# A change to a kernel

A Trainium2 kernel in raw Bass. Each change is traced through the code before it is run; then its result is given, and at the end why.

## The inputs

From the reference program:

~~~python
kernel_name = 'mk_seq_postln_d2_jaxref_r8_0b02cb'
~~~

The reference program's inputs, by name, type and shape:

~~~text
L0_attn_x: float32 [32, 256, 128]
L0_attn_W_in: float32 [256, 128]
L0_attn_conv_w: float32 [128, 4]
L0_attn_conv_b: float32 [128]
L0_attn_W_dt: float32 [128, 128]
L0_attn_b_dt: float32 [128]
L0_attn_A_log: float32 [128, 16]
L0_attn_Bp: float32 [128, 16]
L0_attn_Cp: float32 [128, 16]
L0_attn_Dp: float32 [128]
L0_attn_W_out: float32 [128, 128]
L0_ffn_w1_w: float32 [512, 128]
L0_ffn_w1_s: float32 [512]
L0_ffn_w2_w: float32 [512, 128]
L0_ffn_w2_s: float32 [512]
L0_ffn_h1_w: float32 [512, 512]
L0_ffn_h1_s: float32 [512]
L0_ffn_h2_w: float32 [512, 512]
L0_ffn_h2_s: float32 [512]
L0_ffn_w3_w: float32 [128, 512]
L0_ffn_w3_s: float32 [128]
L1_attn_Wq: float32 [128, 1024]
L1_attn_Wk: float32 [128, 1024]
L1_attn_Wv: float32 [128, 1024]
L1_attn_W_pre_th: float32 [16, 16]
L1_attn_W_post_th: float32 [16, 16]
L1_attn_mem_k: float32 [16, 4, 64]
L1_attn_mem_v: float32 [16, 4, 64]
L1_attn_head_scale_params: float32 [1, 16, 1, 1]
L1_attn_Wg: float32 [128, 1024]
L1_attn_bg: float32 [1024]
L1_attn_Wo: float32 [1024, 128]
L1_ffn_w1_w: float32 [512, 128]
L1_ffn_w1_s: float32 [512]
L1_ffn_w2_w: float32 [512, 128]
L1_ffn_w2_s: float32 [512]
L1_ffn_h1_w: float32 [512, 512]
L1_ffn_h1_s: float32 [512]
L1_ffn_h2_w: float32 [512, 512]
L1_ffn_h2_s: float32 [512]
L1_ffn_w3_w: float32 [128, 512]
L1_ffn_w3_s: float32 [128]
~~~

## The kernel

This version passes the check below. Parts that the changes do not touch are left out, as marked.

~~~python
from contextlib import ExitStack
import numpy as np
import concourse.bass as bass
from concourse import mybir
F32 = mybir.dt.float32
ALU = mybir.AluOpType
ACT = mybir.ActivationFunctionType
AXIS = mybir.AxisListType
P = 128
SEQS, SEQ = 32, 256
STATES, TAPS = 16, 4
HID = 512
HC = HID // P
HEADS, DH, MEM, TOPK = 16, 64, 4, 64
INNER = HEADS * DH
IC = INNER // P
KEYS = MEM + SEQ
# ... lines 18 to 21 left out
LN_EPS = 1e-5
# ... lines 23 to 26 left out
EXP_LN, SILU, GELU = "natural_log_exp_and_others", "silu_and_others", "gelu_and_others"
def seen_by(group):
    return MEM + QG * (group + 1)
class Room:
    def __init__(self, nc, ctx):
        self.nc, self.ctx = nc, ctx
    def sem(self, name):
        return self.ctx.enter_context(self.nc.semaphore(name))
    def sems(self, name, n):
        return [self.sem(f"{name}{i}") for i in range(n)]
    def sb(self, name, shape):
        return self.ctx.enter_context(self.nc.sbuf_tensor(name, shape, F32))
    def sbs(self, name, shape, n):
        return [self.sb(f"{name}{i}", shape) for i in range(n)]
class Root:
    STEPS = 4
    def __init__(self, sems, name):
        self.logged = sems.sem(name + "_logged")
        self.guessed = sems.sem(name + "_guessed")
        self.stepped = sems.sem(name + "_stepped")
    def act_guess(self, act, k, v, y, t):
        act.activation(t, v, ACT.Ln).then_inc(self.logged, 1)
        act.wait_ge(self.logged, k + 1)
        act.activation(y, t, ACT.Exp, scale=-0.5).then_inc(self.guessed, 1)
    def pool_step(self, pool, k, v, y, t):
        pool.wait_ge(self.guessed, k + 1)
        pool.tensor_tensor(t, y, y, ALU.mult).then_inc(self.stepped, 1)
        pool.wait_ge(self.stepped, 4 * k + 1)
        pool.tensor_tensor(t, t, v, ALU.mult).then_inc(self.stepped, 1)
        pool.wait_ge(self.stepped, 4 * k + 2)
        pool.tensor_scalar(t, t, -0.5, 1.5, ALU.mult, ALU.add).then_inc(self.stepped, 1)
# ... lines 58 to 81 stand in the diff
        k += self.base
        dve.wait_ge(self.averaged, k + 1)
        dve.tensor_tensor(self.cen[:], r, bank[:, 0:SEQ], ALU.subtract).then_inc(self.centred, 1)
    def act_square(self, act, k):
        k += self.base
        act.wait_ge(self.centred, k + 1)
        act.activation(self.sq[:], self.cen[:], ACT.Square).then_inc(self.squared, 1)
    def pe_var(self, pe, k, bank):
        k += self.base
        pe.wait_ge(self.squared, k + 1)
        pe.matmul(bank[:, 0:1], self.sq[:, 0:P], self.meanmat[:, 0:1], start=True, stop=True)
        pe.matmul(bank[:, 1:2], self.sq[:, P:2 * P], self.meanmat[:, 0:1], start=True, stop=True).then_inc(self.varied, 1)
    def dve_lift(self, dve, k, bank):
        k += self.base
        dve.wait_ge(self.varied, k + 1)
        dve.tensor_scalar(self.var[:], bank[:, 0:2], LN_EPS, None, ALU.add).then_inc(self.lifted, 1)
    def act_root(self, act, k):
        k += self.base
        act.wait_ge(self.lifted, k + 1)
        self.root.act_guess(act, k, self.var[:], self.rs[:], self.t[:])
    def pool_root(self, pool, k):
        k += self.base
        self.root.pool_step(pool, k, self.var[:], self.rs[:], self.t[:])
    def pe_spread(self, pe, k, bank):
        k += self.base
        pe.wait_ge(self.root.stepped, Root.STEPS * (k + 1))
        for t in range(2):
            last = pe.matmul(bank[:, t * P:(t + 1) * P], self.rs[:, t:t + 1].to_broadcast([P, P]), self.ident[:],
                             start=True, stop=True)
        last.then_inc(self.spread, 1)
    def dve_finish(self, dve, k, bank, result):
        k += self.base
# ... lines 114 to 139 stand in the diff
        self.w = {k: room.sb(f"w_{self.name}{k}", shape) for k, shape in shapes.items()}
    def hidden(self, room):
        self.a, self.b = room.sb(f"{self.name}_a", [P, HC, SEQ]), room.sb(f"{self.name}_b", [P, HC, SEQ])
    def load(self, queue, d, sem):
        for k, t in self.w.items():
            queue.dma_start(t[:], d[self.name + k]).then_inc(sem, 16)
    def scale(self, k, m):
        return self.w["s"][:, k * HC + m:k * HC + m + 1]
    def pe_in(self, pe, layer, half, x, made):
        o = self.banks[layer][half]
        for m in range(2):
            c = (2 * half + m) * P
            last = pe.matmul(o[:, m * SEQ:(m + 1) * SEQ], self.w[layer][:, c:c + P], x, start=True, stop=True)
        last.then_inc(made, 1)
    def pe_w1(self, pe, half, x):
        self.pe_in(pe, "w1", half, x, self.w1_made)
    def act_silu(self, act, k, half):
# ... lines 157 to 163 left out
    def pe_w2(self, pe, half, x):
        self.pe_in(pe, "w2", half, x, self.w2_made)
    def dve_gate(self, dve, k, half):
# ... lines 167 to 175 left out
    def pe_hidden(self, pe, layer, m, src, made, ready=None):
# ... lines 177 to 184 left out
    def pe_h1(self, pe, k, m):
        k += self.base
        self.pe_hidden(pe, "h1", m, self.a, self.h1_made, (self.gated, 2 * k) if m == 0 else None)
    def act_h1(self, act, k, half):
# ... lines 189 to 195 left out
    def pe_h2(self, pe, k, m):
        k += self.base
        self.pe_hidden(pe, "h2", m, self.b, self.h2_made, (self.h1_kept, 2 * k) if m == 0 else None)
    def act_h2(self, act, k, half):
# ... lines 200 to 205 left out
        last.then_inc(self.h2_kept, 1)
    def pe_w3(self, pe, k):
        k += self.base
        o = self.banks["w3"][0]
        for c in range(HC):
            if c % 2 == 0:
                pe.wait_ge(self.h2_kept, 2 * k + c // 2 + 1)
            last = pe.matmul(o[:, 0:SEQ], self.w["w3"][:, c, :], self.a[:, c, :], start=c == 0, stop=c == HC - 1)
        last.then_inc(self.w3_made, 1)
    def dve_add(self, dve, k, x, r):
        k += self.base
# ... lines 217 to 222 stand in the diff
        self.d = d
        self.bank = [ctx.enter_context(nc.psum_tensor(f"bank{i}", [P, 512], F32)) for i in range(8)]
        self.x_mid = nc.dram_tensor("x_mid", [P, SEQS * SEQ], F32).ap()
        self.weights0_in, self.weights1_in = room.sem("weights0_in"), room.sem("weights1_in")
        self.ident, self.meanmat = room.sb("w_ident", [P, P]), room.sb("w_meanmat", [P, P])
        self.wq, self.wk, self.wv, self.wg = (room.sb(n, [P, INNER]) for n in ("w_wq", "w_wk", "w_wv", "w_wg"))
        self.wo = room.sb("w_wo", [P, IC, P])
        self.esel = room.sb("w_esel", [P, IC, HEADS])
        self.mask = room.sb("w_mask", [P, QG])
# ... lines 232 to 240 stand in the diff
    def load_block1(self, queue):
        parts = {"wq": self.wq, "wk": self.wk, "wv": self.wv, "wg": self.wg, "wo": self.wo, "esel": self.esel,
                 "mask": self.mask, "hv": self.hv, "mk": self.mk}
        for name, t in parts.items():
            queue.dma_start(t[:], self.d[name]).then_inc(self.weights1_in, 16)
        self.f1.load(queue, self.d, self.weights1_in)
    WEIGHTS1 = 16 * (9 + 6)
# ... lines 248 to 306 stand in the diff
        pe.wait_ge(tapped, TAPS)
# ... lines 308 to 384 stand in the diff
                act.wait_ge(delta_made, b + 1)
            if j >= ND:
# ... lines 387 to 545 stand in the diff
    scalar(nc.scalar)
    vector(nc.vector)
    gpsimd(nc.gpsimd)
    sync(nc.sync)
def attention_phase(nc, sh, ctx, out):
    d, bank, ident = sh.d, sh.bank, sh.ident
# ... lines 552 to 557 stand in the diff
    def width(g):
        return seen_by(g | 1)
    ROW = [sum(width(k) for k in range(g)) for g in range(GROUPS + 1)]
# ... lines 561 to 571 left out
    sq = room.sbs("sq", [P, 512], 2)
# ... lines 573 to 580 left out
    NXB = 3
    xb = room.sbs("xb", [P, MEM + SEQ], NXB)
    E = room.sbs("E", [P, KEYS], 4)
    W = room.sbs("W", [P, KEYS], 2)
# ... lines 585 to 594 left out
    x_loaded, y_out = sems.sems("xb_loaded", NXB), sems.sems("y_out", 2)
# ... lines 596 to 623 left out
    def seq(b):
        return 0 <= b < SEQS
# ... lines 626 to 661 left out
    def tensor(pe):
# ... lines 663 to 791 left out
        for p in range(PERIODS):
            f, r, a = p, p - 1, p - 2
            for t in range(BEATS):
# ... lines 795 to 833 left out
                if t == 25 and seq(a):
                    for half in range(2):
                        pe.wait_ge(f1.silu_made, 2 * (f1.base + a) + half + 1)
# ... lines 837 to 841 left out
                if 35 <= t < 39 and seq(a):
                    f1.pe_h2(pe, a, t - 35)
                if t == 41 and seq(a):
                    f1.pe_w3(pe, a)
                if 40 <= t < 48 and seq(f):
                    score(f, 1, 2 * (t - 40))
                if t == 43 and seq(a):
                    pe.wait_ge(f1.added, f1.base + a + 1)
                    nd.pe_mean(pe, BACK[1], r3[:])
                if t == 45 and seq(a):
                    nd.pe_var(pe, a, BACK[1])
                if t == 48 and seq(a):
                    nd.pe_spread(pe, a, BACK[1])
                if t in (50, 51, 53, 54, 56, 57) and seq(r):
                    n = (50, 51, 53, 54, 56, 57).index(t)
                    if n == 0 and seq(a):
                        pe.wait_ge(nd.normed, nd.base + a + 1)
# ... lines 859 to 863 left out
    def scalar(act):
# ... lines 865 to 944 left out
        def g_keep(b, c2):
            act.wait_ge(g_made, IC // 2 * b + c2 + 1)
            for c in range(2):
                cc = 2 * c2 + c
                last = act.activation(gate[:, cc, :], FRONT[c2 % 2][:, c * SEQ:(c + 1) * SEQ], ACT.Tanh,
                                      bias=hh[:, IC + cc:IC + cc + 1], scale=0.5)
# ... lines 951 to 1040 left out
        for half in range(2):
# ... lines 1042 to 1261 left out
        sh = Shared(nc, ctx, d)
# ... lines 1263 to 1266 left out
def lay_out(i):
    a = {}
    as_is = lambda x: np.ascontiguousarray(np.asarray(x))
# ... lines 1270 to 1276 stand in the diff
    by_chunk = lambda x: np.asarray(x).reshape(-1, P).T
    for b in (0, 1):
        f = lambda n: np.asarray(i[f"L{b}_ffn_{n}"])
# ... lines 1280 to 1287 stand in the diff
    a["wo"] = as_is(g("Wo").reshape(IC, P, P).transpose(1, 0, 2))
    a["preT"], a["postT"] = as_is(g("W_pre_th").T), as_is(g("W_post_th").T)
    mk = g("mem_k").reshape(HEADS * MEM, DH)
    a["mk"] = np.concatenate([mk, mk], 1)
    a["mem_v"] = as_is(g("mem_v").transpose(1, 0, 2).reshape(MEM, INNER))
    scale = np.broadcast_to(g("head_scale_params").reshape(HEADS, 1), (HEADS, DH))
# ... lines 1294 to 1299 stand in the diff
        esel[DH:, c, 2 * c + 1] = 1.0
    a["esel"] = esel
    query = np.arange(P)[:, None] // HEADS
# ... lines 1303 to 1316 left out
~~~

## The check

Each version is built for the chip and then run in the instruction-level simulator with its race detector on. The run must end, and the outputs must be finite and agree with the reference within bounds. A version can fail by a data race, a semaphore race, a deadlock, NaN or inf, wrong values, a read of memory that it has not written, or a refusal by the build. The simulator fills memory that was never written with NaN and refuses most reads of bytes that still belong to an earlier tile.

## Change 1, to the kernel above

~~~diff
--- before.py
+++ after.py
@@ -58,24 +58,14 @@
         pool.wait_ge(self.stepped, 4 * k + 3)
         pool.tensor_tensor(y, y, t, ALU.mult).then_inc(self.stepped, 1)
 class Norm:
-    def __init__(self, room, sems, name, meanmat, ident, after=None):
+    def __init__(self, room, sems, name, meanmat, ident, after):
         self.cen, self.sq = room.sb(name + "_cen", [P, SEQ]), room.sb(name + "_sq", [P, SEQ])
         self.var, self.rs, self.t = (room.sb(f"{name}_{n}", [P, 2]) for n in ("var", "rs", "t"))
         self.meanmat, self.ident = meanmat, ident
-        self.base = 0
-        if after:
-            self.base = SEQS
-            self.averaged, self.centred, self.squared, self.varied = after.averaged, after.centred, after.squared, after.varied
-            self.lifted, self.spread, self.normed, self.root = after.lifted, after.spread, after.normed, after.root
-            return
-        self.averaged = sems.sem(name + "_averaged")
-        self.centred = sems.sem(name + "_centred")
-        self.squared = sems.sem(name + "_squared")
-        self.varied = sems.sem(name + "_varied")
-        self.lifted = sems.sem(name + "_lifted")
-        self.spread = sems.sem(name + "_spread")
-        self.normed = sems.sem(name + "_normed")
-        self.root = Root(sems, name)
+        self.base = SEQS
+        self.averaged, self.spread = sems.sem(name + "_averaged"), sems.sem(name + "_spread")
+        self.centred, self.squared, self.varied = after.centred, after.squared, after.varied
+        self.lifted, self.normed, self.root = after.lifted, after.normed, after.root
     def pe_mean(self, pe, bank, r):
         pe.matmul(bank[:, 0:SEQ], self.meanmat[:], r, start=True, stop=True).then_inc(self.averaged, 1)
     def dve_centre(self, dve, k, bank, r):
@@ -114,26 +104,14 @@
         dve.wait_ge(self.spread, k + 1)
         dve.tensor_tensor(result, self.cen[:], bank[:, 0:SEQ], ALU.mult).then_inc(self.normed, 1)
 class Ffn:
-    def __init__(self, room, sems, name, banks, after=None):
+    def __init__(self, room, sems, name, banks):
         self.name = name
         self.banks = banks
-        self.base = 0
-        if after:
-            self.base = SEQS
-            self.w1_made, self.silu_made, self.w2_made, self.gated = after.w1_made, after.silu_made, after.w2_made, after.gated
-            self.h1_made, self.h1_kept, self.h2_made, self.h2_kept = after.h1_made, after.h1_kept, after.h2_made, after.h2_kept
-            self.w3_made, self.added = after.w3_made, after.added
-            return
-        self.w1_made = sems.sem(name + "_w1_made")
-        self.silu_made = sems.sem(name + "_silu_made")
-        self.w2_made = sems.sem(name + "_w2_made")
-        self.gated = sems.sem(name + "_gated")
-        self.h1_made = sems.sem(name + "_h1_made")
-        self.h1_kept = sems.sem(name + "_h1_kept")
-        self.h2_made = sems.sem(name + "_h2_made")
-        self.h2_kept = sems.sem(name + "_h2_kept")
-        self.w3_made = sems.sem(name + "_w3_made")
-        self.added = sems.sem(name + "_added")
+        self.base = SEQS
+        self.w3_made, self.added = sems.sem(name + "_w3_made"), sems.sem(name + "_added")
+    def follow(self, before):
+        self.w1_made, self.silu_made, self.w2_made, self.gated = before.w1_made, before.silu_made, before.w2_made, before.gated
+        self.h1_made, self.h1_kept, self.h2_made, self.h2_kept = before.h1_made, before.h1_kept, before.h2_made, before.h2_kept
     def weigh(self, room):
         shapes = {"w1": [P, HID], "w2": [P, HID], "h1": [P, HC, HID], "h2": [P, HC, HID], "w3": [P, HC, P],
                   "s": [P, 4 * HC + 1]}
@@ -217,6 +195,122 @@
         dve.wait_ge(self.w3_made, k + 1)
         dve.scalar_tensor_tensor(out=r, in0=self.banks["w3"][0][:, 0:SEQ], scalar=self.w["s"][:, 4 * HC:4 * HC + 1], in1=x,
                                  op0=ALU.mult, op1=ALU.add).then_inc(self.added, 1)
+class WideNorm:
+    def __init__(self, room, sems, name, bank, meanmat):
+        self.bank, self.meanmat = bank, meanmat
+        self.sq, self.var, self.rs, self.t = (room.sb(f"{name}_{n}", [P, SEQ]) for n in ("sq", "var", "rs", "t"))
+        self.centred = sems.sem(name + "_centred")
+        self.squared = sems.sem(name + "_squared")
+        self.varied = sems.sem(name + "_varied")
+        self.lifted = sems.sem(name + "_lifted")
+        self.normed = sems.sem(name + "_normed")
+        self.root = Root(sems, name)
+    def act_square(self, act, k):
+        act.wait_ge(self.centred, k + 1)
+        act.activation(self.sq[:], self.bank[:, 0:SEQ], ACT.Square).then_inc(self.squared, 1)
+    def pe_var(self, pe, k):
+        pe.wait_ge(self.squared, k + 1)
+        pe.matmul(self.bank[:, SEQ:2 * SEQ], self.meanmat[:], self.sq[:], start=True, stop=True).then_inc(self.varied, 1)
+    def dve_lift(self, dve, k):
+        dve.wait_ge(self.varied, k + 1)
+        dve.tensor_scalar(self.var[:], self.bank[:, SEQ:2 * SEQ], LN_EPS, None, ALU.add).then_inc(self.lifted, 1)
+    def act_log(self, act, k):
+        act.wait_ge(self.lifted, k + 1)
+        act.activation(self.t[:], self.var[:], ACT.Ln).then_inc(self.root.logged, 1)
+    def act_guess(self, act, k):
+        act.wait_ge(self.root.logged, k + 1)
+        act.activation(self.rs[:], self.t[:], ACT.Exp, scale=-0.5).then_inc(self.root.guessed, 1)
+    def pool_root(self, pool, k):
+        self.root.pool_step(pool, k, self.var[:], self.rs[:], self.t[:])
+    def dve_finish(self, dve, k, result):
+        dve.wait_ge(self.root.stepped, Root.STEPS * (k + 1))
+        dve.tensor_tensor(result, self.bank[:, 0:SEQ], self.rs[:], ALU.mult).then_inc(self.normed, 1)
+class Feed:
+    def __init__(self, room, sems, banks):
+        self.A, self.B, self.C, self.D, self.E = banks
+        shapes = {"w1": [P, HID], "w2": [P, HID], "h1": [P, HC, HID], "h2": [P, HC, HID], "w3": [P, HID], "rows": [P, 4, HID],
+                  "s3": [P, 1]}
+        self.w = {k: room.sb("w_f0" + k, shape) for k, shape in shapes.items()}
+        self.w3c, self.cen3 = room.sb("w3c", [P, HC, P]), room.sb("cen3", [P, P])
+        self.a, self.b, self.c = (room.sb(f"f0_{n}", [P, HC, SEQ]) for n in ("a", "b", "c"))
+        self.scaled = sems.sem("f0_scaled")
+        self.w1_made, self.silu_made = sems.sem("f0_w1_made"), sems.sem("f0_silu_made")
+        self.w2_made, self.gated = sems.sem("f0_w2_made"), sems.sem("f0_gated")
+        self.h1_made, self.h1_kept = sems.sem("f0_h1_made"), sems.sem("f0_h1_kept")
+        self.h2_made, self.h2_kept = sems.sem("f0_h2_made"), sems.sem("f0_h2_kept")
+    LOADS = 7
+    def load(self, queue, d, sem):
+        for k, t in self.w.items():
+            queue.dma_start(t[:], d["f0" + k]).then_inc(sem, 16)
+    def pool_scale(self, pool):
+        rows = self.w["rows"]
+        for n, k in enumerate(("w1", "w2")):
+            pool.tensor_tensor(self.w[k][:], self.w[k][:], rows[:, n, :], ALU.mult).then_inc(self.scaled, 1)
+        for n, k in enumerate(("h1", "h2")):
+            by_out = rows[:, 2 + n, :].unsqueeze(1).to_broadcast([P, HC, HID])
+            pool.tensor_tensor(self.w[k][:], self.w[k][:], by_out, ALU.mult).then_inc(self.scaled, 1)
+    def pe_in(self, pe, layer, half, o, x, made):
+        for m in range(2):
+            c = (2 * half + m) * P
+            last = pe.matmul(o[:, m * SEQ:(m + 1) * SEQ], self.w[layer][:, c:c + P], x, start=True, stop=True)
+        last.then_inc(made, 1)
+    def pe_w1(self, pe, n, half, x):
+        if n and half == 0:
+            pe.wait_ge(self.gated, 2 * n)
+        if n and half:
+            pe.wait_ge(self.h1_kept, 2 * n - 1)
+        self.pe_in(pe, "w1", half, (self.C, self.D)[half], x, self.w1_made)
+    def act_silu(self, act, n, half):
+        act.wait_ge(self.w1_made, 2 * n + half + 1)
+        if n and half == 0:
+            act.wait_ge(self.h1_made, 2 * n)
+        o = (self.C, self.D)[half]
+        act.activation(self.a[:, 2 * half:2 * half + 2, :].rearrange("p c t -> p (c t)"), o[:], ACT.Silu).then_inc(self.silu_made, 1)
+    def pe_w2(self, pe, n, half, x):
+        if n and half == 0:
+            pe.wait_ge(self.h1_kept, 2 * n)
+        if half:
+            pe.wait_ge(self.silu_made, 2 * n + 1)
+        self.pe_in(pe, "w2", half, (self.E, self.C)[half], x, self.w2_made)
+    def dve_gate(self, dve, n, half):
+        dve.wait_ge(self.silu_made, 2 * n + half + 1)
+        dve.wait_ge(self.w2_made, 2 * n + half + 1)
+        view = self.a[:, 2 * half:2 * half + 2, :].rearrange("p c t -> p (c t)")
+        dve.tensor_tensor(view, (self.E, self.C)[half][:], view, ALU.mult).then_inc(self.gated, 1)
+    def pe_hidden(self, pe, layer, m, o, src, made):
+        for c in range(HC):
+            last = pe.matmul(o[:, (m % 2) * SEQ:(m % 2 + 1) * SEQ], self.w[layer][:, c, m * P:(m + 1) * P], src[:, c, :],
+                             start=c == 0, stop=c == HC - 1)
+        if m % 2:
+            last.then_inc(made, 1)
+    def pe_h1(self, pe, n, m):
+        if m == 0:
+            pe.wait_ge(self.silu_made, 2 * n + 2)
+            pe.wait_ge(self.gated, 2 * n + 2)
+        self.pe_hidden(pe, "h1", m, (self.D, self.E)[m // 2], self.a, self.h1_made)
+    def act_h1(self, act, n, half):
+        act.wait_ge(self.h1_made, 2 * n + half + 1)
+        if n and half == 0:
+            act.wait_ge(self.h2_made, 2 * n)
+        view = self.b[:, 2 * half:2 * half + 2, :].rearrange("p c t -> p (c t)")
+        act.activation(view, (self.D, self.E)[half][:], ACT.Gelu).then_inc(self.h1_kept, 1)
+    def pe_h2(self, pe, n, m):
+        if m == 0:
+            pe.wait_ge(self.h1_kept, 2 * n + 2)
+            if n:
+                pe.wait_ge(self.h2_kept, 2 * n)
+        self.pe_hidden(pe, "h2", m, (self.A, self.B)[m // 2], self.b, self.h2_made)
+    def act_h2(self, act, n, half, read):
+        act.wait_ge(self.h2_made, 2 * n + half + 1)
+        if n and half == 0:
+            act.wait_ge(read, n)
+        view = self.c[:, 2 * half:2 * half + 2, :].rearrange("p c t -> p (c t)")
+        act.activation(view, (self.A, self.B)[half][:], ACT.Gelu).then_inc(self.h2_kept, 1)
+    def pe_w3(self, pe, n, o):
+        for c in range(HC):
+            if c % 2 == 0:
+                pe.wait_ge(self.h2_kept, 2 * n + c // 2 + 1)
+            pe.matmul(o[:, 0:SEQ], self.w3c[:, c, :], self.c[:, c, :], start=c == 0, stop=False)
 class Shared:
     def __init__(self, nc, ctx, d):
         room = self.room = Room(nc, ctx)
@@ -232,9 +326,7 @@
         self.hv = room.sb("w_hv", [P, 2 * IC])
         self.mk = room.sb("w_mk", [HEADS * MEM, 2 * DH])
         bank = self.bank
-        self.f0 = Ffn(room, room, "f0", {"w1": [bank[2], bank[3]], "w2": [bank[4], bank[2]], "h1": [bank[3], bank[4]],
-                                         "h2": [bank[2], bank[3]], "w3": [bank[4]]})
-        self.f1 = Ffn(room, room, "f1", {k: bank[6:8] for k in ("w1", "w2", "h1", "h2", "w3")}, self.f0)
+        self.f1 = Ffn(room, room, "f1", {k: bank[6:8] for k in ("w1", "w2", "h1", "h2", "w3")})
         self.f1.weigh(room)
         self.mid_out = room.sems("mid_out", 2)
         self.mixed_end = [room.sem(f"mixer_{e}_end") for e in ("pe", "act", "dve", "pool")]
@@ -248,59 +340,54 @@
 def mixer_phase(nc, sh, ctx):
     d, bank, ident = sh.d, sh.bank, sh.ident
     sems, room = sh.room, Room(nc, ctx)
-    w_in, w_res, w_dt, w_out = (room.sb("w_" + n, [P, P]) for n in ("w_in", "w_resT", "w_dtT", "w_outT"))
-    vec, ssm = room.sb("w_vec", [P, 7]), room.sb("w_ssm", [P, 3 * STATES])
-    f0 = sh.f0
-    f0.weigh(room)
-    f0.hidden(room)
-    WEIGHTS0 = 16 * (2 + 6 + 6)
+    w_in, w_res, w_dt, w_out = (room.sb("w_" + n, [P, P]) for n in ("w_in", "w_resT", "w_dtT", "w_out"))
+    vec, ssm, cenmat = room.sb("w_vec", [P, 7]), room.sb("w_ssm", [P, 3 * STATES]), room.sb("w_cenmat", [P, P])
+    FBANK = bank[0]
+    f0 = sh.f0 = Feed(room, sems, bank[3:8])
+    WEIGHTS0 = 16 * (9 + Feed.LOADS)
     conv_b, b_dt, Dp = vec[:, 4:5], vec[:, 5:6], vec[:, 6:7]
-    conv_d, w_conv = room.sb("conv_d", [P, TAPS, P]), room.sb("w_conv", [P, TAPS, P])
+    conv_d, w_conv, w_outc = room.sb("conv_d", [P, TAPS, P]), room.sb("w_conv", [P, TAPS, P]), room.sb("w_outc", [P, P])
     neg_a, bc = room.sb("neg_a", [P, STATES]), room.sb("bc", [P, STATES])
-    mix_d = room.sb("mix_d", [P, STATES, P])
-    part_y = room.sbs("part_y", [P, SEQ], 2)
-    NX, ND = 4, 8
+    NX, ND, NH = 4, 20, 4
     x_in = room.sbs("x_in", [P, 4 + SEQ], NX)
-    xc, delta, dx = (room.sbs(n, [P, SEQ], 2) for n in ("xc", "delta", "dx"))
+    xc, delta, dx, y = (room.sbs(n, [P, SEQ], 2) for n in ("xc", "delta", "dx", "y"))
     sres = room.sbs("sres", [P, SEQ], 3)
-    va, e_, u, lu, rl = (room.sb("sp_" + n, [P, SEQ]) for n in ("va", "e", "u", "lu", "rl"))
-    dA, hs = room.sbs("dA", [P, SEQ], ND), room.sbs("hs", [P, SEQ], ND)
+    va, e_, u, err, lu, rl = (room.sb("sp_" + n, [P, SEQ]) for n in ("va", "e", "u", "err", "lu", "rl"))
+    dA, hs = room.sbs("dA", [P, SEQ], ND), room.sbs("hs", [P, SEQ], NH)
     z = room.sb("z", [P, SEQ])
-    r0, r1 = room.sb("r0", [P, SEQ]), room.sb("r1", [P, SEQ])
-    x_a, x_b = room.sbs("x_a", [P, SEQ], 2), room.sbs("x_b", [P, SEQ], 2)
-    na = sh.na = Norm(room, sems, "na", sh.meanmat, ident)
-    nb = sh.nb = Norm(room, sems, "nb", sh.meanmat, ident)
+    x_a, x_b = room.sbs("x_a", [P, SEQ], 3), room.sbs("x_b", [P, SEQ], 2)
+    na = sh.na = WideNorm(room, sems, "na", bank[1], sh.meanmat)
+    nb = sh.nb = WideNorm(room, sems, "nb", bank[2], sh.meanmat)
     x_loaded = sems.sems("x_loaded", NX)
     padded, tapped, folded, conv_ready = (sems.sem(n) for n in ("padded", "tapped", "folded", "conv_ready"))
+    out_folded, out_ready, w3_folded, w3_ready = (sems.sem(n) for n in ("out_folded", "out_ready", "w3_folded", "w3_ready"))
     a_made, const_made = sems.sem("a_made"), sems.sem("const_made")
     conved, xc_made, sres_made, dt_made = (sems.sem(n) for n in ("conved", "xc_made", "sres_made", "dt_made"))
-    absed, exped, logged = sems.sem("absed"), sems.sem("sp_exped"), sems.sem("sp_logged")
+    absed, rectified, exped, logged = (sems.sem(n) for n in ("absed", "rectified", "sp_exped", "sp_logged"))
     plus_made, erred, parted, dx_made = (sems.sem(n) for n in ("plus_made", "erred", "parted", "dx_made"))
-    delta_made = sems.sem("delta_made")
-    decayed, scanned, summed, y_parted = (sems.sem(n) for n in ("decayed", "scanned", "summed", "y_parted"))
-    y_made, z_made, projected, r0_made = (sems.sem(n) for n in ("y_made", "z_made", "projected", "r0_made"))
-    YBANK, FBANK, OBANK, LBANK = bank[0:2], bank[5], bank[6], bank[7]
-    ON_DVE = [s for s in range(STATES) if s % 3 == 2]
-    ON_PE = [s for s in range(STATES) if s % 3 != 2]
-    PARTS = 1 + len(ON_DVE)
-    PERIODS = SEQS + 4
+    delta_made, y_begun = sems.sem("delta_made"), sems.sem("y_begun")
+    decayed, scanned, summed, z_made = (sems.sem(n) for n in ("decayed", "scanned", "summed", "z_made"))
+    PERIODS = SEQS + 5
+    ABS, LOG_B, SQUARE_A, LOG_SP, LOG_A = 2, 5, 8, 8, 12
+    Z, LIFT_B, RL, GATE, END_B, LIFT_A, DELTA, END_A = 1, 0, 3, 6, 11, 8, 10, 14
+    VAR_A = 1
     def seq(b):
         return 0 <= b < SEQS
     def sync(sp):
-        for name, t in (("ident", ident), ("meanmat", sh.meanmat), ("w_in", w_in), ("w_resT", w_res), ("w_dtT", w_dt),
-                        ("w_outT", w_out), ("vec", vec), ("ssm", ssm)):
+        for name, t in (("w_in", w_in), ("ident", ident), ("vec", vec), ("ssm", ssm), ("w_resT", w_res), ("w_dtT", w_dt),
+                        ("w_out", w_out), ("cenmat", cenmat), ("meanmat", sh.meanmat)):
             sp.dma_start(t[:], d[name]).then_inc(sh.weights0_in, 16)
         f0.load(sp, d, sh.weights0_in)
         for p in range(-1, PERIODS):
             if seq(p + 1):
                 b = p + 1
                 if b >= NX:
-                    sp.wait_ge(r0_made, b - NX + 1)
+                    sp.wait_ge(na.centred, b - NX + 1)
                 sp.dma_start(x_in[b % NX][:, 4:], d["xT"][:, b * SEQ:(b + 1) * SEQ]).then_inc(x_loaded[b % NX], 16)
             if p == 1:
                 sh.load_block1(sp)
-            if seq(p - 4):
-                b = p - 4
+            if seq(p - 5):
+                b = p - 5
                 sp.wait_ge(nb.normed, b + 1)
                 sp.dma_start(sh.x_mid[:, b * SEQ:(b + 1) * SEQ], x_b[b % 2][:]).then_inc(sh.mid_out[b % 2], 16)
     def tensor(pe):
@@ -308,77 +395,66 @@
         for k in range(TAPS):
             last = pe.matmul(bank[0][:, k * P:(k + 1) * P], w_in[:], conv_d[:, k, :], start=True, stop=True)
         last.then_inc(folded, 1)
+        pe.matmul(bank[1][:, 0:P], w_out[:], cenmat[:], start=True, stop=True).then_inc(out_folded, 1)
         pe.wait_ge(const_made, 3)
+        for c in range(HC):
+            last = pe.matmul(bank[2][:, c * P:(c + 1) * P], f0.w["w3"][:, c * P:(c + 1) * P], f0.cen3[:], start=True, stop=True)
+        last.then_inc(w3_folded, 1)
         pe.wait_ge(conv_ready, 1)
         pe.wait_ge(padded, 1)
-        def mix(b, s):
-            pe.wait_ge(scanned, b * STATES + s + 1)
-            if s == 0 and b >= 2:
-                pe.wait_ge(z_made, b - 1)
-            pe.matmul(YBANK[b % 2][:, 0:SEQ], mix_d[:, s, :], hs[(b * STATES + s) % ND][:], start=s == 0, stop=False).then_inc(summed, 1)
-        def mix_end(b):
-            pe.wait_ge(y_parted, PARTS * (b + 1))
-            pe.matmul(YBANK[b % 2][:, 0:SEQ], ident[:], part_y[b % 2][:], start=False, stop=True).then_inc(y_made, 1)
+        pe.wait_ge(out_ready, 1)
+        pe.wait_ge(w3_ready, 1)
+        pe.wait_ge(f0.scaled, 4)
         for p in range(PERIODS):
-            f, s_, o, n, l = p, p - 1, p - 2, p - 3, p - 4
-            for t in range(STATES):
-                if t == 0 and seq(o):
-                    mix(o, STATES - 1)
-                if t == 1 and seq(o):
-                    mix_end(o)
-                if t == 0 and seq(l):
-                    pe.wait_ge(f0.added, l + 1)
-                    nb.pe_mean(pe, LBANK, r1[:])
-                if t == 0 and seq(n):
-                    pe.wait_ge(na.normed, n + 1)
-                    f0.pe_w1(pe, 0, x_a[n % 2][:])
-                    f0.pe_w1(pe, 1, x_a[n % 2][:])
-                if t == 1 and seq(f):
-                    x = x_in[f % NX]
-                    pe.wait_ge(x_loaded[f % NX], 16 * (f // NX + 1))
-                    if f:
-                        pe.wait_ge(parted, f)
-                    for k in range(TAPS):
-                        pe.matmul(FBANK[:, 0:SEQ], w_conv[:, k, :], x[:, 1 + k:1 + k + SEQ], start=k == 0, stop=k == TAPS - 1)
-                    pe.matmul(FBANK[:, SEQ:2 * SEQ], w_res[:], x[:, 4:], start=True, stop=True).then_inc(conved, 1)
-                if t == 2 and seq(n):
-                    if n:
-                        pe.wait_ge(f0.added, n)
-                    f0.pe_w2(pe, 0, x_a[n % 2][:])
-                    pe.wait_ge(f0.silu_made, 2 * n + 1)
-                    f0.pe_w2(pe, 1, x_a[n % 2][:])
-                if t == 3 and seq(f):
+            f, o, n, m, l = p, p - 2, p - 3, p - 4, p - 5
+            if seq(f):
+                x = x_in[f % NX]
+                pe.wait_ge(x_loaded[f % NX], 16 * (f // NX + 1))
+                if f:
+                    pe.wait_ge(absed, f)
+                    pe.wait_ge(rectified, f)
+                for k in range(TAPS):
+                    pe.matmul(FBANK[:, 0:SEQ], w_conv[:, k, :], x[:, 1 + k:1 + k + SEQ], start=k == 0, stop=k == TAPS - 1)
+                pe.matmul(FBANK[:, SEQ:2 * SEQ], w_res[:], x[:, 4:], start=True, stop=True).then_inc(conved, 1)
+            if seq(n):
+                pe.wait_ge(na.normed, n + 1)
+                f0.pe_w1(pe, n, 0, x_a[n % 3][:])
+            if seq(l):
+                if l:
+                    pe.wait_ge(nb.normed, l)
+                f0.pe_w3(pe, l, nb.bank)
+                pe.matmul(nb.bank[:, 0:SEQ], cenmat[:], x_a[l % 3][:], start=False, stop=True).then_inc(nb.centred, 1)
+            if seq(n):
+                f0.pe_w1(pe, n, 1, x_a[n % 3][:])
+            for k in range(HC):
+                if seq(m):
+                    f0.pe_h2(pe, m, k)
+                if k == 1 and seq(l):
+                    nb.pe_var(pe, l)
+                if k == 1 and seq(f):
                     pe.wait_ge(sres_made, f + 1)
                     pe.matmul(FBANK[:, 0:SEQ], w_dt[:], xc[f % 2][:], start=True, stop=True).then_inc(dt_made, 1)
-                if t == 3 and seq(o):
-                    pe.wait_ge(z_made, o + 1)
-                    pe.matmul(OBANK[:, 0:SEQ], w_out[:], z[:], start=True, stop=True).then_inc(projected, 1)
-                if t == 4 and seq(l):
-                    nb.pe_var(pe, l, LBANK)
-                if 4 <= t < 8 and seq(n):
-                    f0.pe_h1(pe, n, t - 4)
-                if t == 5 and seq(o):
-                    pe.wait_ge(r0_made, o + 1)
-                    na.pe_mean(pe, OBANK, r0[:])
-                if t == 8 and seq(l):
-                    nb.pe_spread(pe, l, LBANK)
-                if t == 8 and seq(o):
-                    na.pe_var(pe, o, OBANK)
-                if 9 <= t < 13 and seq(n):
-                    f0.pe_h2(pe, n, t - 9)
-                if t == 13 and seq(o):
-                    na.pe_spread(pe, o, OBANK)
-                if t == 14 and seq(n):
-                    f0.pe_w3(pe, n)
-                if seq(s_) and t and t - 1 in ON_PE:
-                    mix(s_, t - 1)
+            if seq(n):
+                f0.pe_w2(pe, n, 0, x_a[n % 3][:])
+                f0.pe_w2(pe, n, 1, x_a[n % 3][:])
+            if seq(o):
+                pe.wait_ge(z_made, o + 1)
+                if o:
+                    pe.wait_ge(na.normed, o)
+                pe.matmul(na.bank[:, 0:SEQ], w_outc[:], z[:], start=True, stop=False)
+                pe.matmul(na.bank[:, 0:SEQ], cenmat[:], x_in[o % NX][:, 4:], start=False, stop=True).then_inc(na.centred, 1)
+            for k in range(HC):
+                if seq(n):
+                    f0.pe_h1(pe, n, k)
+                if k == VAR_A and seq(o):
+                    na.pe_var(pe, o)
         pe.wait_ge(nb.normed, SEQS)
         pe.sem_inc(sh.mixed_end[0], 1)
     def scalar(act):
         act.wait_ge(sh.weights0_in, WEIGHTS0)
         act.preload_act_table_set(EXP_LN)
         act.activation(neg_a[:], ssm[:, 0:STATES], ACT.Exp).then_inc(a_made, 1)
-        act.wait_ge(const_made, 3)
+        act.wait_ge(const_made, 1)
         def decay(b, s):
             j = b * STATES + s
             if s == 0:
@@ -387,159 +463,166 @@
                 act.wait_ge(scanned, j - ND + 1)
             act.activation(dA[j % ND][:], delta[b % 2][:], ACT.Exp, scale=neg_a[:, s:s + 1]).then_inc(decayed, 1)
         for p in range(PERIODS):
-            f, s_, o, n, l = p, p - 1, p - 2, p - 3, p - 4
+            f, s_, o, n, m, l = p, p - 1, p - 2, p - 3, p - 4, p - 5
             act.preload_act_table_set(SILU)
-            if seq(n):
-                f0.act_silu(act, n, 0)
-                f0.act_silu(act, n, 1)
             if seq(f):
                 act.wait_ge(conved, f + 1)
                 if f >= 2:
-                    act.wait_ge(y_parted, PARTS * (f - 2) + 1)
+                    act.wait_ge(dx_made, f - 1)
+                    act.wait_ge(y_begun, f - 1)
                 if f >= 3:
                     act.wait_ge(z_made, f - 2)
                 act.activation(xc[f % 2][:], FBANK[:, 0:SEQ], ACT.Silu, bias=conv_b).then_inc(xc_made, 1)
                 act.activation(sres[f % 3][:], FBANK[:, SEQ:2 * SEQ], ACT.Silu).then_inc(sres_made, 1)
+            if seq(n):
+                f0.act_silu(act, n, 0)
+                f0.act_silu(act, n, 1)
             act.preload_act_table_set(EXP_LN)
-            for s in range(4):
+            if seq(l):
+                nb.act_square(act, l)
+            for s in range(STATES):
                 if seq(s_):
                     decay(s_, s)
-            if seq(l):
-                nb.act_square(act, l)
-            if seq(f):
-                act.wait_ge(dt_made, f + 1)
-                if f:
-                    act.wait_ge(parted, f)
-                act.activation(va[:], FBANK[:, 0:SEQ], ACT.Abs, bias=b_dt).then_inc(absed, 1)
-                act.wait_ge(absed, f + 1)
-                act.activation(e_[:], va[:], ACT.Exp, scale=-1.0).then_inc(exped, 1)
-            for s in range(4, 7):
-                if seq(s_):
-                    decay(s_, s)
-            if seq(l):
-                nb.act_root(act, l)
+                if s == ABS and seq(f):
+                    act.wait_ge(dt_made, f + 1)
+                    act.activation(va[:], FBANK[:, 0:SEQ], ACT.Abs, bias=b_dt).then_inc(absed, 1)
+                if s == ABS + 1 and seq(f):
+                    act.wait_ge(absed, f + 1)
+                    if f:
+                        act.wait_ge(erred, 2 * f)
+                    act.activation(e_[:], va[:], ACT.Exp, scale=-1.0).then_inc(exped, 1)
+                if s == LOG_B and seq(l):
+                    nb.act_log(act, l)
+                if s == LOG_B + 1 and seq(l):
+                    nb.act_guess(act, l)
+                if s == SQUARE_A and seq(o):
+                    na.act_square(act, o)
+                if s == LOG_SP and seq(f):
+                    act.wait_ge(plus_made, f + 1)
+                    act.activation(lu[:], u[:], ACT.Ln).then_inc(logged, 1)
+                if s == LOG_A and seq(o):
+                    na.act_log(act, o)
+                if s == LOG_A + 1 and seq(o):
+                    na.act_guess(act, o)
+            act.preload_act_table_set(GELU)
+            if seq(m):
+                f0.act_h2(act, m, 0, nb.centred)
+                f0.act_h2(act, m, 1, nb.centred)
             if seq(n):
-                act.preload_act_table_set(GELU)
                 f0.act_h1(act, n, 0)
                 f0.act_h1(act, n, 1)
-            if seq(o):
-                na.act_square(act, o)
-            if seq(n):
-                act.preload_act_table_set(EXP_LN)
-            for s in range(7, 12):
-                if seq(s_):
-                    decay(s_, s)
-            if seq(f):
-                act.wait_ge(plus_made, f + 1)
-                act.activation(lu[:], u[:], ACT.Ln).then_inc(logged, 1)
-            if seq(o):
-                na.act_root(act, o)
-            for s in range(12, 16):
-                if seq(s_):
-                    decay(s_, s)
-            if seq(n):
-                act.preload_act_table_set(GELU)
-                f0.act_h2(act, n, 0)
-                f0.act_h2(act, n, 1)
         act.wait_ge(nb.normed, SEQS)
         act.sem_inc(sh.mixed_end[1], 1)
     def vector(dve):
         dve.wait_ge(sh.weights0_in, WEIGHTS0)
         for k in range(TAPS):
             dve.tensor_scalar(conv_d[:, k, :], ident[:], vec[:, k:k + 1], None, ALU.mult).then_inc(tapped, 1)
-        dve.wait_ge(folded, 1)
-        dve.tensor_copy(w_conv[:].rearrange("p k n -> p (k n)"), bank[0][:]).then_inc(conv_ready, 1)
         dve.wait_ge(a_made, 1)
         dve.tensor_scalar(neg_a[:], neg_a[:], -1.0, None, ALU.mult).then_inc(const_made, 1)
         dve.tensor_tensor(bc[:], ssm[:, STATES:2 * STATES], ssm[:, 2 * STATES:3 * STATES], ALU.mult).then_inc(const_made, 1)
-        dve.wait_ge(const_made, 2)
-        for s in range(STATES):
-            last = dve.tensor_scalar(mix_d[:, s, :], ident[:], bc[:, s:s + 1], None, ALU.mult)
-        last.then_inc(const_made, 1)
+        dve.tensor_scalar(f0.cen3[:], cenmat[:], f0.w["s3"][:], None, ALU.mult).then_inc(const_made, 1)
+        dve.wait_ge(folded, 1)
+        dve.tensor_copy(w_conv[:].rearrange("p k n -> p (k n)"), bank[0][:]).then_inc(conv_ready, 1)
+        dve.wait_ge(out_folded, 1)
+        dve.tensor_copy(w_outc[:], bank[1][:, 0:P]).then_inc(out_ready, 1)
+        dve.wait_ge(w3_folded, 1)
+        dve.tensor_copy(f0.w3c[:].rearrange("p c n -> p (c n)"), bank[2][:]).then_inc(w3_ready, 1)
+        dve.wait_ge(const_made, 3)
         def scan(b, s):
             j = b * STATES + s
             if s == 0:
                 dve.wait_ge(dx_made, b + 1)
             dve.wait_ge(decayed, j + 1)
-            was = j - ND
-            if was >= 0 and was % STATES in ON_PE:
-                dve.wait_ge(summed, was // STATES * len(ON_PE) + ON_PE.index(was % STATES) + 1)
-            dve.tensor_tensor_scan(hs[j % ND][:], dA[j % ND][:], dx[b % 2][:], 0.0, ALU.mult, ALU.add).then_inc(scanned, 1)
-        def part(b, s):
-            dve.wait_ge(scanned, b * STATES + s + 1)
-            dve.wait_ge(y_parted, PARTS * b + 1 + ON_DVE.index(s))
-            dve.scalar_tensor_tensor(out=part_y[b % 2][:], in0=hs[(b * STATES + s) % ND][:], scalar=bc[:, s:s + 1],
-                                     in1=part_y[b % 2][:], op0=ALU.mult, op1=ALU.add).then_inc(y_parted, 1)
+            if j >= NH:
+                dve.wait_ge(summed, j - NH + 1)
+            dve.tensor_tensor_scan(hs[j % NH][:], dA[j % ND][:], dx[b % 2][:], 0.0, ALU.mult, ALU.add).then_inc(scanned, 1)
+        def add_up(b, s):
+            j = b * STATES + s
+            dve.wait_ge(scanned, j + 1)
+            if s == 0:
+                dve.wait_ge(y_begun, b + 1)
+            if j:
+                dve.wait_ge(summed, j)
+            dve.scalar_tensor_tensor(out=y[b % 2][:], in0=hs[j % NH][:], scalar=bc[:, s:s + 1], in1=y[b % 2][:], op0=ALU.mult,
+                                     op1=ALU.add).then_inc(summed, 1)
         for p in range(PERIODS):
-            f, s_, o, n, l = p, p - 1, p - 2, p - 3, p - 4
+            f, s_, o, n, m, l = p, p - 1, p - 2, p - 3, p - 4, p - 5
             for t in range(STATES):
-                if t == 0 and seq(s_):
-                    if s_ >= 2:
-                        dve.wait_ge(y_made, s_ - 1)
-                    dve.tensor_scalar(part_y[s_ % 2][:], xc[s_ % 2][:], Dp, None, ALU.mult).then_inc(y_parted, 1)
                 if seq(s_):
                     scan(s_, t)
-                    if t and t - 1 in ON_DVE:
-                        part(s_, t - 1)
-                if t == 1 and seq(l):
-                    nb.dve_centre(dve, l, LBANK, r1[:])
-                if t == 2 and seq(o):
-                    dve.wait_ge(y_made, o + 1)
+                if t == 0 and seq(o):
+                    add_up(o, STATES - 1)
+                if t and seq(s_):
+                    add_up(s_, t - 1)
+                if t == Z and seq(o):
+                    dve.wait_ge(summed, STATES * (o + 1))
                     if o:
-                        dve.wait_ge(projected, o)
-                    dve.tensor_tensor(z[:], YBANK[o % 2][:, 0:SEQ], sres[o % 3][:], ALU.mult).then_inc(z_made, 1)
-                if t in (3, 4) and seq(n):
-                    f0.dve_gate(dve, n, t - 3)
-                if t == 4 and seq(o):
-                    dve.wait_ge(projected, o + 1)
-                    dve.tensor_tensor(r0[:], OBANK[:, 0:SEQ], x_in[o % NX][:, 4:], ALU.add).then_inc(r0_made, 1)
-                if t == 5 and seq(f):
-                    dve.wait_ge(absed, f + 1)
-                    dve.tensor_scalar(rl[:], FBANK[:, 0:SEQ], b_dt, 0.0, ALU.add, ALU.max)
-                    dve.wait_ge(exped, f + 1)
-                    dve.tensor_scalar(u[:], e_[:], 1.0, None, ALU.add).then_inc(plus_made, 1)
-                if t == 5 and seq(l):
-                    nb.dve_lift(dve, l, LBANK)
-                if t == 6 and seq(o):
-                    na.dve_centre(dve, o, OBANK, r0[:])
-                if t == 6 and seq(f):
-                    dve.wait_ge(plus_made, f + 1)
-                    dve.scalar_tensor_tensor(out=va[:], in0=u[:], scalar=1.0, in1=e_[:], op0=ALU.subtract,
-                                             op1=ALU.subtract).then_inc(erred, 1)
-                if t == 7 and seq(f):
-                    dve.wait_ge(erred, f + 1)
-                    dve.tensor_tensor(rl[:], rl[:], va[:], ALU.subtract).then_inc(parted, 1)
-                if t == 9 and seq(l):
+                        dve.wait_ge(na.centred, o)
+                    dve.wait_ge(sres_made, o + 1)
+                    dve.tensor_tensor(z[:], y[o % 2][:], sres[o % 3][:], ALU.mult).then_inc(z_made, 1)
+                if t == LIFT_B and seq(l):
+                    nb.dve_lift(dve, l)
+                if t == RL and seq(f):
+                    dve.wait_ge(dt_made, f + 1)
+                    if f:
+                        dve.wait_ge(delta_made, f)
+                    dve.tensor_scalar(rl[:], FBANK[:, 0:SEQ], b_dt, 0.0, ALU.add, ALU.max).then_inc(rectified, 1)
+                if t == GATE and seq(n):
+                    f0.dve_gate(dve, n, 0)
+                if t == GATE + 1 and seq(n):
+                    f0.dve_gate(dve, n, 1)
+                if t == END_B and seq(l):
                     if l >= 2:
                         dve.wait_ge(sh.mid_out[l % 2], 16 * (l // 2))
-                    nb.dve_finish(dve, l, LBANK, x_b[l % 2][:])
-                if t == 9 and seq(o):
-                    na.dve_lift(dve, o, OBANK)
-                if t == 12 and seq(f):
+                    nb.dve_finish(dve, l, x_b[l % 2][:])
+                if t == LIFT_A and seq(o):
+                    na.dve_lift(dve, o)
+                if t == DELTA and seq(f):
                     dve.wait_ge(parted, f + 1)
                     dve.wait_ge(logged, f + 1)
                     if f >= 2:
                         dve.wait_ge(decayed, STATES * (f - 1))
                     dve.tensor_tensor(delta[f % 2][:], rl[:], lu[:], ALU.add).then_inc(delta_made, 1)
-                if t == 13 and seq(f):
+                if t == DELTA + 1 and seq(f):
                     dve.wait_ge(delta_made, f + 1)
                     dve.wait_ge(xc_made, f + 1)
+                    if f >= 2:
+                        dve.wait_ge(scanned, STATES * (f - 1))
                     dve.tensor_tensor(dx[f % 2][:], delta[f % 2][:], xc[f % 2][:], ALU.mult).then_inc(dx_made, 1)
-                if t == 14 and seq(o):
-                    na.dve_finish(dve, o, OBANK, x_a[o % 2][:])
-                if t == 15 and seq(n):
-                    f0.dve_add(dve, n, x_a[n % 2][:], r1[:])
+                if t == END_A and seq(o):
+                    if o >= 3:
+                        dve.wait_ge(nb.centred, o - 2)
+                    na.dve_finish(dve, o, x_a[o % 3][:])
         dve.wait_ge(nb.normed, SEQS)
         dve.sem_inc(sh.mixed_end[2], 1)
     def gpsimd(pool):
         for k in range(NX):
             last = pool.memset(x_in[k][:, 0:4], 0.0)
         last.then_inc(padded, 1)
+        pool.wait_ge(sh.weights0_in, WEIGHTS0)
+        f0.pool_scale(pool)
         for p in range(PERIODS):
-            if seq(p - 4):
-                nb.pool_root(pool, p - 4)
-            if seq(p - 2):
-                na.pool_root(pool, p - 2)
+            f, o, l = p, p - 2, p - 5
+            if seq(f):
+                if f >= 2:
+                    pool.wait_ge(z_made, f - 1)
+                pool.wait_ge(xc_made, f + 1)
+                pool.tensor_scalar(y[f % 2][:], xc[f % 2][:], Dp, 1.0, ALU.mult, ALU.mult).then_inc(y_begun, 1)
+                pool.wait_ge(exped, f + 1)
+                if f:
+                    pool.wait_ge(logged, f)
+                pool.tensor_scalar(u[:], e_[:], 1.0, 1.0, ALU.add, ALU.mult).then_inc(plus_made, 1)
+                pool.wait_ge(plus_made, f + 1)
+                pool.tensor_scalar(err[:], u[:], 1.0, 1.0, ALU.subtract, ALU.mult).then_inc(erred, 1)
+                pool.wait_ge(erred, 2 * f + 1)
+                pool.tensor_tensor(err[:], err[:], e_[:], ALU.subtract).then_inc(erred, 1)
+                pool.wait_ge(erred, 2 * f + 2)
+                pool.wait_ge(rectified, f + 1)
+                pool.tensor_tensor(rl[:], rl[:], err[:], ALU.subtract).then_inc(parted, 1)
+            if seq(l):
+                nb.pool_root(pool, l)
+            if seq(o):
+                na.pool_root(pool, o)
         pool.wait_ge(nb.normed, SEQS)
         pool.sem_inc(sh.mixed_end[3], 1)
     tensor(nc.tensor)
@@ -552,6 +635,7 @@
     sems, room = sh.room, Room(nc, ctx)
     f1 = sh.f1
     f1.hidden(room)
+    f1.follow(sh.f0)
     SLOT, PERIODS, KM = 8, SEQS + 2, HEADS * MEM
     BEATS = QUADS * SLOT
     pre, post = room.sb("pre", [P, P]), room.sb("post", [P, P])
@@ -1270,7 +1354,7 @@
     a["xT"] = as_is(np.asarray(i["L0_attn_x"]).reshape(SEQS * SEQ, P).T)
     w_in = np.asarray(i["L0_attn_W_in"])
     a["w_in"], a["w_resT"] = as_is(w_in[:P]), as_is(w_in[P:].T)
-    a["w_dtT"], a["w_outT"] = as_is(np.asarray(i["L0_attn_W_dt"]).T), as_is(np.asarray(i["L0_attn_W_out"]).T)
+    a["w_dtT"], a["w_out"] = as_is(np.asarray(i["L0_attn_W_dt"]).T), as_is(i["L0_attn_W_out"])
     col = lambda n: np.asarray(i[n]).reshape(-1, 1)
     a["vec"] = np.concatenate([np.asarray(i["L0_attn_conv_w"]), col("L0_attn_conv_b"), col("L0_attn_b_dt"), col("L0_attn_Dp")], 1)
     a["ssm"] = np.concatenate([np.asarray(i[f"L0_attn_{n}"]) for n in ("A_log", "Bp", "Cp")], 1)
@@ -1280,8 +1364,13 @@
         a[f"f{b}w1"], a[f"f{b}w2"] = as_is(f("w1_w").T), as_is(f("w2_w").T)
         for n in ("h1", "h2"):
             a[f"f{b}{n}"] = as_is(f(n + "_w").T.reshape(HC, P, HID).transpose(1, 0, 2))
-        a[f"f{b}w3"] = as_is(f("w3_w").T.reshape(HC, P, P).transpose(1, 0, 2))
-        a[f"f{b}s"] = np.concatenate([by_chunk(f(n + "_s")) for n in ("w1", "w2", "h1", "h2", "w3")], 1)
+        if b == 0:
+            a["f0w3"], a["f0s3"] = as_is(f("w3_w")), as_is(f("w3_s").reshape(P, 1))
+            rows = np.stack([f(n + "_s") for n in ("w1", "w2", "h1", "h2")])
+            a["f0rows"] = as_is(np.broadcast_to(rows, (P, 4, HID)))
+        else:
+            a["f1w3"] = as_is(f("w3_w").T.reshape(HC, P, P).transpose(1, 0, 2))
+            a["f1s"] = np.concatenate([by_chunk(f(n + "_s")) for n in ("w1", "w2", "h1", "h2", "w3")], 1)
     g = lambda n: np.asarray(i[f"L1_attn_{n}"])
     for n in ("q", "k", "v", "g"):
         a["w" + n] = as_is(g("W" + n))
@@ -1294,6 +1383,7 @@
     a["hv"] = np.concatenate([by_chunk(as_is(scale)), by_chunk(g("bg"))], 1)
     a["ident"] = np.eye(P, dtype=np.float32)
     a["meanmat"] = np.full((P, P), 1.0 / P, np.float32)
+    a["cenmat"] = a["ident"] - a["meanmat"]
     esel = np.zeros((P, IC, HEADS), np.float32)
     for c in range(IC):
         esel[:DH, c, 2 * c] = 1.0
~~~

### Trace

1. The diff in order.
   - `Norm`: `base = SEQS` always; `averaged` and `spread` become new semaphores; the rest come from `after`.
   - `Ffn`: `base = SEQS`; `w3_made` and `added` are new; eight others arrive by `follow`.
   - New `WideNorm` (one bank; centring folded into matmuls) and `Feed` (five banks).
   - `Shared`: `f1` is built without `f0`.
   - Mixer: banks 0 (`FBANK`), 1 (`na`), 2 (`nb`), 3 to 7 (`Feed`); 20 `dA`, 4 `hs`, a new `y`; states summed on DVE; softplus steps on Pool.
   - Attention: `f1.follow(sh.f0)`. Host: `w_out`, `cenmat`, `f0rows`, `f0s3`, a raw `f0w3`.

2. Load counts. The sync list names nine tensors and `Feed.w` holds seven, so `16 * (9 + Feed.LOADS)` = 256, which matches. Each name read has a host array: `f0rows` is [P, 4, HID] and `f0s3` is [P, 1]. Closed.

3. Space. Shared comes to about 45 KB per partition. The mixer adds about 114 KB: Feed 45,572 bytes, `dA` 20,480, norms 8,192 and the remainder. About 159 KB is well below the roughly 208 KiB that the Trainium skill gives as usable in its SBUF page.

4. Setup folds. Bank 0 goes to `w_conv`, bank 1 to `w_outc`, bank 2 to `w3c`. Is any of the banks reused early? PE waits `conv_ready`, `out_ready`, `w3_ready` and `scaled` 4 before the period loop, and those follow the copies. `cen3` is written before `const_made` reaches 3, which PE awaits before reading it. `neg_a` is negated before `const_made` 1, which ACT awaits. Closed.

5. Slot reuse in the mixer.
   - `y[f % 2]`: Pool waits `z_made` f-1, so at f=2 the reader of sequence 0 is done.
   - `x_a[o % 3]`: at o=3 DVE waits `nb.centred` 1, after the `cenmat` matmul of l=0, the last reader.
   - `hs`: at j=4 the scan waits `summed` 1.
   - `dA`: at j=20 ACT waits `scanned` 1.
   - `va`: Abs of f overwrites what Exp of f-1 read. `decay(s_, 0)` comes earlier on ACT and waits for delta of f-1, which needs `parted` and so `exped`.
   - `rl`: waits `delta_made` f. `x_in`: waits `na.centred` b-3.
   
   All close.

6. `Feed` banks. C serves w1 half 0 then w2 half 1, which waits `silu_made` 2n+1; the next w1 waits `gated` 2n. D waits `h1_kept` 2n-1. E waits `h1_kept` 2n. A and B wait `h2_kept` 2n. `a`, `b`, `c` wait `h1_made` 2n, `h2_made` 2n and `nb.centred`. Closed.

7. Mixer progress at a middle period, p=10. PE issues conv for 10, w1 for 7, w3 for 5, h2 for 6, w2, the projection for 8, then h1. DVE gates at t=6 on w2, which needs only earlier work; h1 waits for that gate; `na.pe_var` follows after k=1; `LIFT_A` at t=8 precedes the ACT log at s=12. No cycle appears. At p=36 only l=31 remains and it runs alone.

8. Are the two reads of `FBANK` after `dt_made` ordered? ACT runs `activation(va[:], FBANK[:, 0:SEQ], ACT.Abs ...)` after `dt_made`. DVE runs `tensor_scalar(rl[:], FBANK[:, 0:SEQ], ...)`, also after `dt_made`; the former `dve.wait_ge(absed, f + 1)` went with the old block. At p=0 both can start together. The Trainium skill's PSUM page says two engines on one bank and quadrant collide, reads against reads included. Nothing orders the pair. Whether the check's detector counts two reads is not shown, so this stays a possible bank conflict.

9. Shared counters entering attention. After 32 mixer sequences `centred`, `squared`, `varied`, `lifted` and `normed` stand at 32, `root.stepped` at 128, and `silu_made`, `gated`, `h1_kept`, `h2_kept` at 64. With base 32 the attention waits for 33 and 2*32+1 = 65 fit these.

10. Do the new semaphores fit the base too? `self.averaged, self.spread = sems.sem(...)` start at 0, and `WideNorm` never touches them. `pe_mean` gives `.then_inc(self.averaged, 1)`, so the first call makes it 1. `dve_centre` does `k += self.base`, then `dve.wait_ge(self.averaged, k + 1)`: for k=0 that is 32 + 0 + 1 = 33. Before the change the counter had been shared with the mixer and stood at 32.

11. Could 33 be reached by later increments? `nd.pe_mean` runs once per sequence, and `pe_var` two beats later waits `squared` 33. `squared` needs `act_square`, which waits `centred` 33, which comes only from the blocked `dve_centre`. PE therefore stops after one `pe_mean`, with `averaged` at 1. The cycle closes on every schedule. The left-out attention lines are unchanged by the diff, and before it no extra increment was needed, so no printed line lifts the count.

12. The same fault elsewhere. `w3_made` starts at 0, yet `dve_add` waits base + 1 = 33; the first `pe_w3` makes it 1. PE's `pe.wait_ge(f1.added, f1.base + a + 1)` asks for 33 as well. `spread` likewise waits 33 against 1. Each would hang by itself.

13. Forecast. The mixer should run through its 37 periods, apart from the unordered pair of reads in step 8, which would come earlier if the detector counts two reads of a bank. The certain fault is the fresh counters paired with a base of 32: the first attention-phase norm or third feed-forward layer waits for 33 on a semaphore holding 1, and all engines stop. A hang is expected.

Verdict before the run: it deadlocks (chance of passing: 4 in 100).

### Result

The version failed with a data race.

~~~text
PsumBankConflict: PSUM bank conflict (core 0): Activation READ(bank0) and the earlier DVE READ(bank0) both use PSUM bank 0, partitions 0-31, and nothing orders them: the earlier instruction is DVE instruction #11 and engine Activation is only synchronized with DVE instructions through #10.
Prior Instruction I-4898 : DVE TensorScalarPtr wait:S[dt_made]>=1 out=[dt.float32@sp_rl_set:[[256, 128], [1, 256]]] in=[dt.float32@bank0_set:[[512, 128], [1, 256]], dt.float32@w_vec_set+5:[[7, 128], [1, 1]], 0] op0=AluOpType.add reverse0=False op1=AluOpType.max reverse1=False apply_transpose=False is_tensor_scalar_addr=False is_scalar_tensor_tensor=False is_tensor_tensor_scan=False negate_second_output=False  update:S[rectified]++1
Current Instruction I-2469 : ACT Activation wait:S[dt_made]>=1 out=[dt.float32@sp_va_set:[[256, 128], [1, 256]]] in=[dt.float32@bank0_set:[[512, 128], [1, 256]], dt.float32@w_vec_set+5:[[7, 128], [1, 1]], 1, 0] func=ActivationFunctionType.Abs  update:S[absed]++1
~~~

## Trying a fix

Step 8: I-4898 (DVE, `rectified`) and I-2469 (ACT, `absed`) both read bank0 behind `dt_made`>=1 alone. The repair restores the DVE wait on `absed`. The waits found in steps 10 to 12 also hold: with a base of 32, `averaged`, `spread`, `w3_made` and `added` need counters standing at 32.

~~~diff
--- before.py
+++ after.py
@@ -64,5 +64,5 @@
         self.meanmat, self.ident = meanmat, ident
         self.base = SEQS
-        self.averaged, self.spread = sems.sem(name + "_averaged"), sems.sem(name + "_spread")
+        self.averaged, self.spread = after.averaged, after.spread
         self.centred, self.squared, self.varied = after.centred, after.squared, after.varied
         self.lifted, self.normed, self.root = after.lifted, after.normed, after.root
@@ -109,5 +109,4 @@
         self.banks = banks
         self.base = SEQS
-        self.w3_made, self.added = sems.sem(name + "_w3_made"), sems.sem(name + "_added")
     def follow(self, before):
         self.w1_made, self.silu_made, self.w2_made, self.gated = before.w1_made, before.silu_made, before.w2_made, before.gated
@@ -368,4 +367,6 @@
     delta_made, y_begun = sems.sem("delta_made"), sems.sem("y_begun")
     decayed, scanned, summed, z_made = (sems.sem(n) for n in ("decayed", "scanned", "summed", "z_made"))
+    na.averaged, na.spread, nb.averaged, nb.spread = conved, dt_made, z_made, delta_made
+    sh.f1.w3_made, sh.f1.added = xc_made, dx_made
     PERIODS = SEQS + 5
     ABS, LOG_B, SQUARE_A, LOG_SP, LOG_A = 2, 5, 8, 8, 12
@@ -564,5 +565,5 @@
                     nb.dve_lift(dve, l)
                 if t == RL and seq(f):
-                    dve.wait_ge(dt_made, f + 1)
+                    dve.wait_ge(absed, f + 1)
                     if f:
                         dve.wait_ge(delta_made, f)
~~~

Abs now ends before DVE reads `FBANK`, and it needs nothing that DVE issues from t=3 on in that period. The six borrowed counters each end the mixer at 32, and their mixer increments precede `nb.normed` 32, so attention's increments come after the counted ones. The remaining risk is a left-out attention line, such as a norm whose `after` is likely but unseen, or a later fault that the early stop hid. Chance of passing: 80 in 100.

The patched version passed the check.

The run confirms that the patched version passes; it was not run on a chip. The `absed` wait cures the read conflict. The other hunks take back the fresh counters of `Norm` and `Ffn`. The run does not test the counter hunks alone, and that each norm's `after` has the borrowed counters rests on left-out lines. The opposite order does not work with this placement. If ACT waited for `rectified` before Abs, then from f=1 on DVE would reach that increment only after `scan(s_, 3)`, which waits for a decay that ACT issues after Abs, and both engines would stop.

## Why change 1 failed

Two engines that read one PSUM bank and quadrant need an order, as the message demands. The Trainium skill's PSUM page says such reads raise `PSUM_COLLISION`, on 20 of 20 executes, and that colliding readers mostly get wrong data, so the results on a chip would be at risk whenever the two reads overlap in time. Before the change, `dve.wait_ge(absed, f + 1)` protected the read. From f=1 on, `scan(s_, 3)` already orders it behind Abs; f=0 has no such scan.

The trace in hindsight. Step 8 found the pair and the lost `absed` wait, then weakened it: "Whether the check's detector counts two reads is not shown, so this stays a possible bank conflict". Step 13 ranked it below the hang. The check lists a data race among its failures, and the cited page counts reads against reads. At period 0 no printed wait orders the two, so that pair was unordered on every schedule, long before attention. It had to come first.

The waits found in steps 10 to 12 hold: 33 on `averaged`, `spread`, `w3_made` and `added`, all starting at 0. Step 11 errs on `nd`: at `t == 43` a wait for `f1.added` 33 stands before `nd.pe_mean`, so PE could not reach that call and `averaged` of `nd` would stay at 0, not 1. That hang was not run, because the conflict stopped the version earlier. The patched version removes its cause by giving these waits mixer counters that stand at 32.

To carry over. When a change replaces a wait between two engines that read one PSUM bank and quadrant, check that something still orders the reads, since two reads conflict as well; rank an unordered pair in an early phase above a certain hang in a later one.
